# A change to a kernel

A Trainium2 kernel in Tile. Each change is traced through the code before it is run; then its result is given, and at the end why.

## The reference

~~~python
import numpy as np
import jax
import jax.numpy as jnp
def _softmax(x, axis=-1):
    return jax.nn.softmax(x, axis=axis)
def _gelu(x):
    return jax.nn.gelu(x, approximate=True)
def _silu(x):
    return jax.nn.silu(x)
def _sigmoid(x):
    return jax.nn.sigmoid(x)
def _layernorm(x, axis=-1, eps=1e-05):
    m = jnp.mean(x, axis=axis, keepdims=True)
    v = jnp.var(x, axis=axis, keepdims=True)
    return (x - m) / jnp.sqrt(v + eps)
def _scatter_add(tgt, idx, src, axis=0):
    return tgt.at[idx].add(src)
def _segment_sum(src, seg, n):
    return jax.ops.segment_sum(src, seg, n)
kernel_name = 'mk_gnn_preln_d1_gnn_r8_ca77dd'
def setup_inputs(seed: int=0):
    np.random.seed(seed)
    _w = jnp.asarray
    def _rec_inputs():
        import jax
        import jax.numpy as jnp
        _gk = jax.random.key(seed)
        x = -0.000202 + 1 * jax.random.normal(jax.random.fold_in(_gk, 1), (6250, 128), jnp.float32)
        src = jax.random.randint(jax.random.fold_in(_gk, 2), (200000,), 0, 6250, jnp.int32)
        dst = jnp.minimum((6250 * jax.random.uniform(jax.random.fold_in(_gk, 3), (200000,)) ** 2.0).astype(jnp.int32), 49999)
        _o = jnp.argsort(dst, stable=True)
        src = src[_o]
        dst = dst[_o]
        edge_attr_20 = jax.random.uniform(jax.random.fold_in(_gk, 11), (200000, 20), jnp.float32, 0.0, 1)
        edge_weight1 = jax.random.uniform(jax.random.fold_in(_gk, 13), (200000, 1), jnp.float32, 0.0, 1)
        return (x, src, dst, edge_attr_20, edge_weight1)
    x, src, dst, edge_attr_20, edge_weight1 = _rec_inputs()
    def _L0_gnn_setup():
        import jax, jax.numpy as jnp
        import numpy as np
        N_ATOMS = 6250
        N_PAIRS = 200000
        F = 128
        NF = 128
        RBF = 20
        LOG2 = float(np.log(2.0))
        def shifted_softplus(x):
            return jax.nn.softplus(x) - LOG2
        key = jax.random.key(seed)
        ks = jax.random.split(key, 12)
        inv = lambda n: 1.0 / np.sqrt(n)
        return {'atomic_embedding': jax.random.normal(ks[0], (N_ATOMS, F), jnp.float32), 'pair_indices': jax.random.randint(ks[1], (2, N_PAIRS), 0, N_ATOMS, jnp.int32), 'f_ij': jax.random.uniform(ks[2], (N_PAIRS, RBF), jnp.float32), 'f_ij_cutoff': jax.random.uniform(ks[3], (N_PAIRS, 1), jnp.float32), 'W_in': jax.random.normal(ks[4], (F, NF), jnp.float32) * inv(F), 'W_f1': jax.random.normal(ks[5], (RBF, NF), jnp.float32) * inv(RBF), 'b_f1': jnp.zeros((NF,), jnp.float32), 'W_f2': jax.random.normal(ks[6], (NF, NF), jnp.float32) * inv(NF), 'b_f2': jnp.zeros((NF,), jnp.float32), 'W_o1': jax.random.normal(ks[7], (NF, F), jnp.float32) * inv(NF), 'b_o1': jnp.zeros((F,), jnp.float32), 'W_o2': jax.random.normal(ks[8], (F, F), jnp.float32) * inv(F), 'b_o2': jnp.zeros((F,), jnp.float32)}
    _L0_gnn_all = _L0_gnn_setup()
    _L0_gnn_in = {k: v for k, v in _L0_gnn_all.items() if k in ('W_in', 'W_f1', 'b_f1', 'W_f2', 'b_f2', 'W_o1', 'b_o1', 'W_o2', 'b_o2')}
    del _L0_gnn_all
    return {'x': x, 'src': src, 'dst': dst, 'edge_attr_20': edge_attr_20, 'edge_weight1': edge_weight1, 'L0_gnn_W_in': _L0_gnn_in['W_in'], 'L0_gnn_W_f1': _L0_gnn_in['W_f1'], 'L0_gnn_b_f1': _L0_gnn_in['b_f1'], 'L0_gnn_W_f2': _L0_gnn_in['W_f2'], 'L0_gnn_b_f2': _L0_gnn_in['b_f2'], 'L0_gnn_W_o1': _L0_gnn_in['W_o1'], 'L0_gnn_b_o1': _L0_gnn_in['b_o1'], 'L0_gnn_W_o2': _L0_gnn_in['W_o2'], 'L0_gnn_b_o2': _L0_gnn_in['b_o2']}
def reference(x, src, dst, edge_attr_20, edge_weight1, L0_gnn_W_in, L0_gnn_W_f1, L0_gnn_b_f1, L0_gnn_W_f2, L0_gnn_b_f2, L0_gnn_W_o1, L0_gnn_b_o1, L0_gnn_W_o2, L0_gnn_b_o2):
    import jax
    import jax.numpy as jnp
    def _L0_gnn_ref(atomic_embedding, pair_indices, f_ij, f_ij_cutoff, W_in, W_f1, b_f1, W_f2, b_f2, W_o1, b_o1, W_o2, b_o2):
        import jax, jax.numpy as jnp
        import numpy as np
        N_ATOMS = 6250
        N_PAIRS = 200000
        F = 128
        NF = 128
        RBF = 20
        LOG2 = float(np.log(2.0))
        def shifted_softplus(x):
            return jax.nn.softplus(x) - LOG2
        idx_i = pair_indices[0]
        idx_j = pair_indices[1]
        x = atomic_embedding @ W_in
        W_ij = shifted_softplus(f_ij @ W_f1 + b_f1) @ W_f2 + b_f2
        W_ij = W_ij * f_ij_cutoff
        x_ij = x[idx_j] * W_ij
        out = jax.ops.segment_sum(x_ij, idx_i, num_segments=N_ATOMS)
        return shifted_softplus(out @ W_o1 + b_o1) @ W_o2 + b_o2
    edge_index = jnp.stack([src, dst])
    h = jnp.maximum(_layernorm(x, axis=-1), 0.0)
    x = x + _L0_gnn_ref(h, edge_index, edge_attr_20, edge_weight1, L0_gnn_W_in, L0_gnn_W_f1, L0_gnn_b_f1, L0_gnn_W_f2, L0_gnn_b_f2, L0_gnn_W_o1, L0_gnn_b_o1, L0_gnn_W_o2, L0_gnn_b_o2)
    return x
_drawn_inputs = setup_inputs
def setup_inputs(seed=0):
    import zlib
    import numpy as np
    out = dict(_drawn_inputs(seed))
    spreads = {'L0_gnn_b_f1': (0.0, 0.1),
     'L0_gnn_b_f2': (0.0, 0.1),
     'L0_gnn_b_o1': (0.0, 0.1),
     'L0_gnn_b_o2': (0.0, 0.1)}
    factors = {}
    for name, (base, spread) in spreads.items():
        noise = np.random.default_rng([zlib.crc32(name.encode()), seed]).standard_normal(out[name].shape)
        drawn = base * np.exp(spread * noise) if base else spread * noise
        out[name] = jnp.asarray(drawn.astype(out[name].dtype))
    for name, factor in factors.items():
        out[name] = (out[name] * factor).astype(out[name].dtype)
    return out
~~~

## The kernel

This version passes the check below. Parts that the changes do not touch are left out, as marked.

~~~python
from contextlib import ExitStack
import concourse.bass as bass
import concourse.tile as tile
from concourse import mybir
from concourse._compat import with_exitstack
F32 = mybir.dt.float32
BF16 = mybir.dt.bfloat16
I32 = mybir.dt.int32
I16 = mybir.dt.int16
F16 = mybir.dt.float16
AF = mybir.ActivationFunctionType
ALU = mybir.AluOpType
AX = mybir.AxisListType
PSUM = bass.MemoryType.PSUM
DRAM = bass.MemoryType.DRAM
SP = mybir.EngineType.SP
EPS = 1e-5
P = 128
SC = 1024
SEG = 512
GRP = 16
CAP = 32
OVC = 64
SLOTS = GRP * CAP + OVC
MP0 = 12
MPGAPS = (2,)
RND = 8
PREP_GAP = 9
TAIL_AHEAD = 5
WIN = 21
WSEG = 256
HB = 64
NR = 3 * WIN
NACC = 4
FPARTS = ((0, 3), (3, 2), (5, 1))
KZ, KX, KS = 64, 106, 108
ZROWS = (64, 43, 22)
# ... lines 38 to 43 stand in the diff
SW = 16
LEARLY = 16
LLATE = 15
LCAP = 7
# ... lines 48 to 54 stand in the diff
    NP = x.shape[0]
    NB, RB, BE = fS.shape
    NSC = dstr.shape[0]
    EP = NSC * SC
    KN = RB + 1
    KF = 6 * RB
    K1 = KF + 3
    FE = RB * BE // P
    HALF = NSC // 2
    NCH = -(-n_edges // P)
    NQ = -(-NCH // 4)
    NPT = NP // P
    groups = node_groups(NP)
    tgroups = [(g * 512, min(4, (NP - g * 512) // P)) for g in range(-(-NP // 512))]
    NG = len(groups)
    XEARLY = min(RND, len(tgroups))
    pl = Plan(NQ)
    NI = len(pl.items)
    caps = base_caps(NP, NQ)
# ... lines 74 to 78 left out
    NS = len(pl.sq)
    LB, LE = listed(NS)
    CE = min(128, EP // P)
    CB = min(4 * NS + 64, EP // P)
# ... lines 83 to 86 left out
    for n, (kind, q) in enumerate(pl.items):
        if kind == "S":
# ... lines 89 to 98 left out
    cp = ctx.enter_context(tc.tile_pool(name="cp", bufs=1))
    dp = ctx.enter_context(tc.tile_pool(name="dp", bufs=1, space=DRAM))
    edge = ctx.enter_context(ExitStack())
    ld = edge.enter_context(tc.tile_pool(name="ld", bufs=3))
    wk = edge.enter_context(tc.tile_pool(name="wk", bufs=2))
# ... lines 104 to 110 left out
    reld = dp.tile([NSC, SC], BF16, name="reld")
    src16 = dp.tile([NSC, SC], I16, name="src16")
    fsd = dp.tile([NB, 3, RB * BE], BF16, name="fsd")
    dropd = dp.tile([P, EP // P], BF16, name="dropd")
    con = cp.tile([P, 16], F32, name="con")
    fmax = cp.tile([P, NB + len(pl.rounds)], F32, name="fmax")
# ... lines 117 to 120 left out
    fst = {}
# ... lines 122 to 172 left out
    def xt_load(g):
        o, T = groups[g]
# ... lines 175 to 178 left out
    def prep_stat(g):
        o, T = groups[g]
        bn = wk.tile([P, 4, 6], F32, tag="bn", name="bn", bufs=1)
        mv = wk.tile([P, 4, 2], F32, tag="mv", name="mv", bufs=1)
        for t in range(T):
            nc.vector.bn_stats(bn[:, t], pst[g]["x"][:, t])
        for t in range(T):
            nc.vector.bn_aggr(mv[:, t], bn[:, t])
# ... lines 187 to 189 left out
    def prep_rs0(g):
        T = groups[g][1]
# ... lines 192 to 195 left out
    def prep_norm(g):
        o, T = groups[g]
# ... lines 198 to 208 left out
    def prep_tp(g):
        T = groups[g][1]
# ... lines 211 to 214 left out
    def prep_relu(g):
        T = groups[g][1]
# ... lines 217 to 219 left out
    def prep_mm(g):
        T = groups[g][1]
        xps = ps.tile([P, 4, P], F32, tag="B", name="xps", bufs=4)
        for t in range(T):
            nc.tensor.matmul(xps[:, t, :], pst[g]["h"][:, t, :], win_sb, start=True, stop=True)
        pst[g]["xs"] = xps
    def prep_x1(g):
        T = groups[g][1]
        x3 = wk.tile([P, 2, 3, P], BF16, tag="x3", name="x3", bufs=1)
        nc.scalar.copy(x3[:, :T, 0], pst[g]["xs"][:, :T])
        pst[g]["x3"] = x3
    def prep_rm(g):
        T = groups[g][1]
        rm = wk.tile([P, 2, P], F32, tag="rm", name="rm", bufs=1)
        nc.vector.tensor_tensor(rm[:, :T], pst[g]["xs"][:, :T], pst[g]["x3"][:, :T, 0], op=ALU.subtract)
        pst[g]["rm"] = rm
    def prep_x2(g):
        T = groups[g][1]
        nc.scalar.copy(pst[g]["x3"][:, :T, 1], pst[g]["rm"][:, :T])
    def prep_x3(g):
        o, T = groups[g]
# ... lines 241 to 247 stand in the diff
                          pst[g]["x3"][:, :T])
        del pst[g]
    def fb_load(b):
        t_ = ld.tile([P, FE], F32, tag="fb", name="fb", bufs=2)
        nc.sync.dma_start(t_, fS[b].rearrange("r e -> (r e)").rearrange("(p e) -> p e", p=P))
        fst[b] = {"f": t_}
    def fb_1(b):
        f3 = wk.tile([P, 3, FE], BF16, tag="f3", name="f3", bufs=2)
        nc.scalar.copy(f3[:, 0], fst[b]["f"])
        fst[b]["f3"] = f3
    def fb_2(b):
        nc.vector.tensor_reduce(fmax[:, b:b + 1], fst[b]["f"], axis=AX.X, op=ALU.max, apply_absolute_value=True)
        fr = wk.tile([P, FE], F32, tag="fr", name="fr", bufs=1)
        nc.vector.tensor_tensor(fr, fst[b]["f"], fst[b]["f3"][:, 0], op=ALU.subtract)
        fst[b]["fr"] = fr
    def fb_3(b):
        nc.scalar.copy(fst[b]["f3"][:, 1], fst[b]["fr"])
# ... lines 265 to 270 stand in the diff
        s = q // 2
        _, regs = nc.values_load_multi_w_load_instructions(
            base_i[s % HALF:s % HALF + 1, s // HALF, 2 * (q % 2):2 * (q % 2) + 2], engines=[SP], min_val=0,
            max_val=caps[s], skip_runtime_bounds_check_because="clamped on the chip to [0, top]")
        return regs
    def load_pair(k):
        qs = pl.sq[2 * k:2 * k + 2]
        n = len(qs) * SEG
        ft = fts[k % len(fts)]
        b, o = k * SC // BE, k * SC % BE
        for g, m in FPARTS:
            nc.sync.dma_start(ft[g * RB:(g + m) * RB, :n],
                              fsd[b, :m].rearrange("g (r e) -> (g r) e", r=RB)[:, o:o + n])
        rb = ld.tile([P, SEG], BF16, tag="rb", name="rb")
        wn = ld.tile([P, 2, P], BF16, tag="wn", name="wn")
        for j, q in enumerate(qs):
            s, o = q // 2, q % 2 * SEG
            nc.sync.dma_start(rb[j * HB:(j + 1) * HB], reld[s:s + 1, o:o + SEG].to_broadcast([HB, SEG]))
            for c, reg in enumerate(bases(q)):
                nc.sync.dma_start(wn[j * HB:j * HB + NR, c, :], tab[bass.ds(reg * 3, NR), :])
        loads[k] = (ft, rb, wn)
    def load_win(q):
        wn = wk.tile([P, 3, P], BF16, tag="wb", name="wb", bufs=pl.nwin)
        for h, reg in enumerate(bases(q)):
            o = KZ + h * WIN
            nc.sync.dma_start(wn[o:o + WIN], tab[bass.ds(reg * 3, NR), :].rearrange("(r k) f -> r k f", k=3))
# ... lines 297 to 299 left out
    def rows3(z, ft):
        for k, n in enumerate(ZROWS):
# ... lines 302 to 304 left out
    def s1_pe(n):
# ... lines 306 to 308 left out
        if kind == "S":
            k, j = divmod(pl.so[q], 2)
            nc.tensor.matmul(z, ws, loads[k][0][:K1, j * SEG:(j + 1) * SEG], start=True, stop=True)
        elif kind == "B":
# ... lines 313 to 315 left out
            for j, _ in enumerate(rows3(z, ft)):
# ... lines 317 to 329 left out
    def s1_oh(n):
        kind, q = pl.items[n]
        if kind != "S":
            return
        k, j = divmod(pl.so[q], 2)
        if j == 0:
            rb = loads[k][1]
            oh = wk.tile([P, 512], BF16, tag="oh", name="oh")
            v = slice(0, len(pl.sq[2 * k:2 * k + 2]) * HB)
            nc.vector.tensor_scalar(oh[v], rb[v], rowid[v], None, op0=ALU.is_equal)
# ... lines 340 to 342 left out
    def sb_load(k):
        t_ = ld.tile([P, SC], I16, tag="sb", name="sb", bufs=4)
        for j, q in enumerate(pl.sq[2 * k:2 * k + 2]):
            s, o = q // 2, q % 2 * SEG
            nc.sync.dma_start(t_[:, j * SEG:(j + 1) * SEG], src16[s:s + 1, o:o + SEG].to_broadcast([P, SEG]))
        sbs[k] = t_
    def summed(n):
        kind, q = pl.items[n]
        return kind == "V" or kind == "S" and not LB <= pl.so[q] < LE
    def s1_eq(n):
# ... lines 353 to 356 left out
        if kind == "S":
            k, j = divmod(pl.so[q], 2)
            c = 4 * pl.so[q]
            nc.vector.tensor_tensor(eq, sbs[k][:, j * SEG:(j + 1) * SEG].rearrange("p (c i) -> p c i", c=4),
                                    srcT_sb[:, c:c + 4].unsqueeze(2).to_broadcast([P, 4, P]), op=ALU.is_equal)
        else:
            nc.vector.tensor_tensor(eq, vq[q]["row"].rearrange("p (c i) -> p c i", c=4),
                                    vq[q]["ex"][:, :, 2:3].to_broadcast([P, 4, P]), op=ALU.is_equal)
# ... lines 365 to 368 left out
    def l_eq(k):
        n = 2 * k
        eq = wk.tile([P, 8, P], BF16, tag="eq", name="eql", bufs=3)
        nc.vector.tensor_tensor(eq, sbs.pop(k).rearrange("p (c i) -> p c i", c=8),
                                srcT_sb[:, n * 4:n * 4 + 8].unsqueeze(2).to_broadcast([P, 8, P]), op=ALU.is_equal)
# ... lines 374 to 400 left out
    def l_index(w):
# ... lines 402 to 408 left out
        nc.vector.tensor_scalar(bad, row, float(P), None, op0=ALU.is_gt)
# ... lines 410 to 414 left out
        ji = sp_.tile([P, 4 * SW], I32, tag="lji", name="lji", bufs=2)
# ... lines 416 to 437 left out
    def l_take(w):
        nc.vector.tensor_reduce(idl[:, w:w + 1], lst.pop(("lid", w))[:, 0:2], axis=AX.X, op=ALU.add)
    def l_load(j):
        t_ = wk.tile([P, NACC, P], F32, tag="f3", name="lm", bufs=2)
# ... lines 442 to 445 left out
    def l_start(j):
        lst["L", j] = {}
    def l_dg(j):
        dg = wk.tile([P, P], F32, tag="dg", name="ldg", bufs=1)
        nc.scalar.mul(dg, idt, idl[:, j:j + 1])
        lst["L", j]["dg"] = dg
    def l_same(j):
        eq = wk.tile([P, P], F32, tag="oeq", name="leq", bufs=1)
        nc.vector.tensor_scalar(eq, lst["L", j].pop("row")[:, :P], idl[:, j:j + 1], None, op0=ALU.is_equal)
        lst["L", j]["eq"] = eq
    def l_sum(j):
        t = ps.tile([P, 512], F32, tag="B", name="lsum", bufs=4)
        for k in range(NACC):
            nc.tensor.matmul(t[:, :P], lst["L", j]["eq"], lst["m", j][:, k], start=(k == 0), stop=(k == NACC - 1))
        nc.tensor.matmul(t[:, P:P + 1], lst["L", j]["eq"], wgt, start=True, stop=True)
        lst["L", j]["sum"] = t
    def l_copy(j):
        s = sp_.tile([P, 132], F32, tag="os", name="os", bufs=3)
        nc.scalar.copy(s[:, :P + 1], lst["L", j].pop("sum")[:, :P + 1])
        lst["L", j]["os"] = s
    def l_ji(j):
        jd = sp_.tile([P, 2], F32, tag="ojd", name="ojd", bufs=3)
        nc.vector.tensor_scalar(jd[:, 0:1], idl[:, j:j + 1], trash, None, op0=ALU.subtract)
        nc.vector.scalar_tensor_tensor(jd[:, 1:2], lst["L", j]["os"][:, P:P + 1], wgt2, jd[:, 0:1], op0=ALU.is_lt,
                                       op1=ALU.mult)
        lst["L", j]["jd"] = jd
    def l_row(j):
        t = ps.tile([P, 512], F32, tag="B", name="lrw", bufs=4)
        nc.tensor.matmul(t[:, :P], onesf, lst["L", j]["dg"], start=True, stop=True)
        lst["L", j]["row"] = t
    def l_int(j):
        ji = sp_.tile([P, 1], I32, tag="oji", name="oji", bufs=2)
        nc.scalar.activation(ji, lst["L", j]["jd"][:, 1:2], AF.Identity, bias=trash)
        lst["L", j]["ji"] = ji
    def l_scatter(j):
        scatter(lst["L", j]["os"][:, :P], lst["L", j]["ji"][:, 0:1])
    def nchunks(n):
        kind, q = pl.items[n]
        return min(4, NCH - 4 * q) if kind == "S" else RND // 2
    def s2_pe_x(n):
        kind, q = pl.items[n]
        j = pl.so[q] % 2 if kind == "S" else 1
# ... lines 488 to 495 left out
        if kind == "S":
# ... lines 497 to 500 left out
        elif kind == "V":
            for j, e in enumerate(pl.rounds[q]):
# ... lines 503 to 510 left out
    def s2_copy(n):
# ... lines 512 to 515 left out
        for c in range(4):
            v = late["c", q // CQ][:, 4 * (q % CQ) + c:4 * (q % CQ) + c + 1] if kind == "S" else vq[q]["ex"][:, c, 0:1]
# ... lines 518 to 555 left out
    def s3_idx(n):
# ... lines 557 to 561 left out
        if kind == "S":
            g, j = divmod(pl.so[q], 4)
            if late.get("jg") != g:
                late["jg"] = g
                late["jd"] = sp_.tile([P, 16], F32, tag="jd", name="jd", bufs=2)
                n16 = min(16, 4 * NS - 16 * g)
# ... lines 568 to 574 left out
    def s3_ji(n):
        if not summed(n):
            return
        ji = sp_.tile([P, 4], I32, tag="ji", name="ji")
        nc.scalar.activation(ji, st[n]["jf"], AF.Identity, bias=trash)
        st[n]["ji"] = ji
    def acc_of(k):
        if k < K1_END:
            return 0
        if k < K2_END:
            return k % 2
        if k < K3_END:
            return k % 3
        if k < RET:
            return k % 4
        return 1 + k % 3
    sc_n = [0]
    def scatter(s, ji, rows=ACC_R):
        k = acc_of(sc_n[0])
        sc_n[0] += 1
# ... lines 595 to 619 stand in the diff
        nc.vector.tensor_tensor(fr, rk[r]["fn"], sts[r % 2][:, :, 1:1 + KN], op=ALU.subtract)
        rk[r]["fr"] = fr
    def nat_3(r):
        nc.scalar.copy(sts[r % 2][:, :, 1 + KN:1 + 2 * KN], rk[r]["fr"])
    def nat_4(r):
        t = sts[r % 2]
        nc.vector.tensor_tensor(t[:, :, 1 + 2 * KN:KZ], rk[r]["fr"], t[:, :, 1 + KN:1 + 2 * KN], op=ALU.subtract)
    def nat_win(r):
        t = sts[r % 2]
# ... lines 629 to 635 stand in the diff
            nc.vector.tensor_tensor(o, rel[:, :, h].unsqueeze(3).to_broadcast([P, RND, 2, WIN]),
                                    iot[:, :WIN].unsqueeze(1).unsqueeze(1).to_broadcast([P, RND, 2, WIN]), op=ALU.is_equal)
    def rank_group(r):
        qs = pl.rounds[r]
        nc4 = 4 * len(qs)
        srcf = wk.tile([P, RND, 4], F32, tag="srcf", name="srcf", bufs=1)
        srcf = srcf.rearrange("p j c -> p (j c)")
        o = 4 * (NS + RND * r)
        nc.vector.tensor_copy(srcf, srcT_sb[:, o:o + 4 * RND])
        n = [P, nc4, GRP - 1]
        nc.vector.tensor_tensor(ge[:, :nc4, 1:GRP], srcf.unsqueeze(2).to_broadcast(n),
                                thr.unsqueeze(1).to_broadcast(n), op=ALU.is_ge)
        G = wk.tile([P, 4 * RND, GRP], BF16, tag="G", name="G", bufs=1)
        nc.vector.tensor_tensor(G[:, :nc4], ge[:, :nc4, :GRP], ge[:, :nc4, 1:], op=ALU.subtract)
        cnt = wk.tile([P, 4 * RND], F32, tag="cnt", name="cnt", bufs=1)
        nc.vector.tensor_reduce(cnt[:, :nc4], ge[:, :nc4, 1:GRP], axis=AX.X, op=ALU.add)
        loc = wk.tile([P, 4 * RND], F32, tag="loc", name="loc", bufs=1)
        nc.vector.scalar_tensor_tensor(loc[:, :nc4], cnt[:, :nc4], float(-GN), srcf, op0=ALU.mult, op1=ALU.add)
        nc.vector.tensor_scalar(sts[r % 2][:, :, KX], loc[:, :nc4], float(-(GN // 2)), None, op0=ALU.add)
        nc.vector.tensor_copy(sts[r % 2][:, :, KX + 1], cnt[:, :nc4])
        rk[r].update(G=G[:, :nc4], cnt=cnt[:, :nc4], n=nc4)
    def before_me(ps_t, src, w):
        n = src.shape[1]
# ... lines 659 to 663 left out
    def rank_count(r):
        n = rk[r]["n"]
        t = ps.tile([P, 512], F32, tag="B", name="rkp", bufs=4)
        before_me(t[:, :n * GRP], rk[r]["G"].rearrange("p x g -> p (x g)"), GRP)
        rk[r]["ps"] = t
    def rank_own(r):
        n = rk[r]["n"]
        pr = wk.tile([P, 4 * RND, GRP], F32, tag="pr", name="pr", bufs=1)[:, :n]
        nc.vector.tensor_tensor(pr, rk[r]["ps"][:, :n * GRP].rearrange("p (x g) -> p x g", g=GRP), rk[r]["G"],
                                op=ALU.mult)
        rank = wk.tile([P, 4 * RND], F32, tag="rank", name="rank", bufs=1)[:, :n]
        nc.vector.tensor_reduce(rank, pr, axis=AX.X, op=ALU.add)
        ov = wk.tile([P, 4 * RND], BF16, tag="ov", name="ov", bufs=1)[:, :n]
        nc.vector.tensor_scalar(ov, rank, float(CAP), None, op0=ALU.is_ge)
        rk[r]["rank"], rk[r]["ov"] = rank, ov
    def rank_over(r):
        t = ps.tile([P, 512], F32, tag="B", name="rko", bufs=4)
        before_me(t[:, :rk[r]["n"]], rk[r]["ov"], 1)
        rk[r]["po"] = t
    def rank_slot(r):
        n = rk[r]["n"]
        po = rk[r]["po"][:, :n]
        ov = rk[r]["ov"]
        a = wk.tile([P, 4 * RND], F32, tag="ra", name="ra", bufs=1)[:, :n]
        nc.vector.scalar_tensor_tensor(a, rk[r]["cnt"], float(CAP), rk[r]["rank"], op0=ALU.mult, op1=ALU.add)
# ... lines 689 to 696 left out
        o = 4 * (NS + RND * r)
        nc.vector.tensor_copy(dropT[:, o:o + n], tn)
        rk[r] = {"pos": pos}
    def perm_oh(q):
        r, j = divmod(pl.bo[q], RND)
        pm = wk.tile([P, 4, SLOTS], BF16, tag="pm", name="pm", bufs=1)
        for c in range(4):
            nc.vector.tensor_scalar(pm[:, c], iot[:, :SLOTS], rk[r]["pos"][:, 4 * j + c:4 * j + c + 1], None,
# ... lines 705 to 759 left out
    def unit_oh(r, s, h):
        qs = pl.rounds[r]
        for q in qs[:RND // 2] if h == 0 else qs[RND // 2:]:
# ... lines 763 to 765 left out
    def unit_pe(r, s):
# ... lines 767 to 771 left out
        for j in range(RND):
            for k in range(3):
                for g in range(4):
                    v = slice(g * CAP, (g + 1) * CAP)
# ... lines 776 to 778 left out
    def unit_evac(r, s):
        for g, t in enumerate(un.pop((r, s))):
# ... lines 781 to 801 left out
    def x_load(g):
        o, T = tgroups[g]
        xts[g] = bms[(len(pl.rounds) + g // RND) % 2][:, g % RND]
        nc.sync.dma_start(xts[g][:, :T], x[o:o + T * P, :].rearrange("(t p) f -> p t f", p=P))
    def load_idx(s, lo, hi):
        dst_sb = tmp(HALF, hi - lo, I32)
        nc.sync.dma_start(dst_sb, dstr[s * HALF:(s + 1) * HALF, lo:hi])
        src_i = tmp(HALF, hi - lo, I32)
        nc.sync.dma_start(src_i, srcr[s * HALF:(s + 1) * HALF, lo:hi])
        idx[s, lo] = (dst_sb, src_i)
    def c_load(b):
        n = min(4 * CQ, EP // P - 4 * CQ * b)
        t_ = ld.tile([P, 4 * CQ], F32, tag="cb", name="cb", bufs=2)
        nc.sync.dma_start(t_[:, :n], cT[:, 4 * CQ * b:4 * CQ * b + n])
        late["c", b] = t_
    def src_cols(a, b):
        t_ = tmp(P, b - a, I32)
        nc.sync.dma_start(t_, srcT[:, a:b])
# ... lines 820 to 826 left out
    with tc.manual_schedule():
# ... lines 828 to 832 left out
        for i in range(3):
            ft_ = cp.tile([P, SC], BF16, name=f"ft{i}")
# ... lines 835 to 843 left out
        nc.sync.dma_start(win_sb, win_)
        nc.sync.dma_start(w1f, wf1)
        wbf = wk.tile([KZ, P], F32, tag="a", name="wbf")
        nc.sync.dma_start(wbf, wfB)
        self_ = cp.tile([P, 3], F32, name="self")
        nc.scalar.dma_start(self_, sel)
        for a, b in ((0, CE), (4 * NS, CB)):
            src_cols(a, b)
            src_narrow(a, b, nc.gpsimd)
        nc.sync.dma_start(w2, wf2)
        nc.vector.memset(bf, 0.0)
        for b in (0, HB):
            nc.sync.dma_start(bf[b:b + 3], bias[0:1, :].to_broadcast([3, P]))
        c_load(0)
        base_i = cp.tile([HALF, 2, SC // WSEG], I32, name="base_i")
# ... lines 859 to 883 left out
        def rel(s, lo, hi):
            dst_sb = idx[s, lo][0]
            k0, k1 = lo // WSEG, hi // WSEG
            b_ = base_i[:, s, k0:k1]
            nc.vector.tensor_scalar(b_, dst_sb[:, ::WSEG], con[:HALF, 5 + s:6 + s], 0.0, op0=ALU.min, op1=ALU.max)
            rel_f = tmp(HALF, hi - lo, F32)
            nc.vector.tensor_tensor(
                rel_f.rearrange("p (h e) -> p h e", e=WSEG), dst_sb.rearrange("p (h e) -> p h e", e=WSEG),
                b_.unsqueeze(2).to_broadcast([HALF, k1 - k0, WSEG]), op=ALU.subtract)
            rel_b = tmp(HALF, hi - lo, BF16)
            nc.vector.tensor_scalar(rel_b, rel_f, 255.0, None, op0=ALU.min)
            nc.sync.dma_start(reld[s * HALF:(s + 1) * HALF, lo:hi], rel_b)
            return rel_f
        def rel_ext(k, rel_f):
            nc.vector.tensor_reduce(ext[:, k:k + 1], rel_f, axis=AX.X, op=ALU.max)
            nc.vector.tensor_reduce(ext[:, 4 + k:5 + k], rel_f, axis=AX.X, op=ALU.min)
        prep_stat(0)
        prep_rs0(0)
        fb_1(0)
        prep_norm(0)
        prep_tp(0)
        fb_2(0)
        prep_relu(0)
# ... lines 907 to 917 stand in the diff
        split3(ws, w1f, K1, 7, "w1")
        load_pair(0)
        wsb = cp.tile([KZ, 3, P], BF16, name="wsb")
        wr = wk.tile([KZ, P], F32, tag="xc", name="wr")
        nc.vector.tensor_copy(wsb[:, 0], wbf)
        nc.vector.tensor_tensor(wr, wbf, wsb[:, 0], op=ALU.subtract)
        nc.vector.tensor_copy(wsb[:, 1], wr)
        nc.vector.tensor_tensor(wsb[:, 2], wr, wsb[:, 1], op=ALU.subtract)
        selb = cp.tile([P, 3], BF16, name="selb")
        nc.vector.tensor_copy(selb, self_)
        selrow = cp.tile([P, P], BF16, name="selrow")
        nc.vector.tensor_copy(selrow, selb[:, 2:3].to_broadcast([P, P]))
        b2p = cp.tile([P, P], BF16, name="b2p")
        split3(b2p, bf, P, 10, "b2")
        b2rep = cp.tile([P, 4, P], BF16, name="b2rep")
        nc.gpsimd.tensor_copy(b2rep, b2p.unsqueeze(1).to_broadcast([P, 4, P]))
        for j in range(ZR * 4 // 10, ZR):
            zero_piece(nc.gpsimd, 0, j)
# ... lines 936 to 940 left out
        sb_load(0)
        load_pair(1)
        if NB > 1:
            fb_load(1)
        hooks = {}
        def at(i, point, fn, *a):
            hooks.setdefault((i, point), []).append((fn, a))
        def run(i, point):
            for fn, a in hooks.pop((i, point), []):
                fn(*a)
        for k in range(2):
            at(1, "D2", rel_ext, k, rel0[k])
        w = (CE + 4 * NS) // 2
        for i, a, b in ((9, CE, w), (11, w, 4 * NS), (13, CB, CB + (EP // P - CB) // 2), (15, CB + (EP // P - CB) // 2, EP // P)):
            at(i, "L", src_cols, a, b)
            at(i + 1, "D2", src_narrow, a, b, nc.vector)
        for b in range(1, -(-NQ // CQ)):
            at(pl.pos[CQ * b] - CQ // 2, "L", c_load, b)
        def half_load(k):
            load_idx(1, k * SEG, (k + 1) * SEG)
        def half_piece(k):
            lo, hi = k * SEG, (k + 1) * SEG
            r = rel(1, lo, hi)
            src_cast(1, lo, hi, nc.vector)
            rel_ext(2 + k, r)
        for k in range(2):
            at(k + 1, "L", half_load, k)
            at(2 * k + 3, "D2", half_piece, k)
        for j in range(ZR):
            at(Z2[j], "L", zero_piece, nc.sync, 2, j)
        for j in range(ZR):
            at(Z3[j], "L", zero_piece, nc.sync, 3, j)
        for g in range(1, NG):
            t0 = pl.prep(g)
            at(t0 - 3, "L", xt_load, g)
            at(t0 - 1, "D2", prep_stat, g)
            at(t0, "A1", prep_rs0, g)
            at(t0, "D2", prep_norm, g)
            at(t0 + 1, "PE2", prep_tp, g)
            at(t0 + 2, "A0", prep_relu, g)
            at(t0 + 2, "PE2", prep_mm, g)
            at(t0 + 3, "A0", prep_x1, g)
# ... lines 983 to 988 stand in the diff
                at(max(0, t0 - 3), "L", fb_load, b)
            at(t0, "A1", fb_1, b)
# ... lines 991 to 996 stand in the diff
            nc.sync.dma_start(bo2b, bias[1:2, :].to_broadcast([P, P]))
            nc.sync.dma_start(bo1_sb, bo1c)
            nc.sync.dma_start(wo1_sb, wo1)
            nc.sync.dma_start(wo2_sb, wo2)
        def late_bias():
            nc.vector.tensor_scalar(nbo1, bo1_sb, -1.0, None, op0=ALU.mult)
            bb = wk.tile([P, 1, P], F32, tag="rm", name="bb", bufs=1)
            nc.vector.tensor_copy(bb[:, 0], bo1_sb.to_broadcast([P, P]))
            bps = ps.tile([P, 4, P], F32, tag="B", name="bps", bufs=4)
            nc.tensor.matmul(bps[:, 0], bb[:, 0], wo2_sb, start=True, stop=True)
            late["bps"] = bps
        def late_add():
            nc.vector.tensor_tensor(bo2b, bo2b, late["bps"][:, 0], op=ALU.add)
        def bound_abs():
            t_ = wk.tile([K1, P], F32, tag="h", name="wabs", bufs=1)
            nc.scalar.activation(t_, w1f, AF.Abs)
            v_ = wk.tile([K1, P], F32, tag="rm", name="wsel", bufs=1)
            nc.vector.tensor_copy(v_, con[:K1, 15:16].to_broadcast([K1, P]))
# ... lines 1015 to 1019 left out
        def bound_max():
            nc.vector.tensor_reduce(zcol[:, 0:1], late["gps"][:, :P], axis=AX.X, op=ALU.max)
        def large_own():
            nc.vector.tensor_reduce(zcol[:, 1:2], fmax, axis=AX.X, op=ALU.max)
# ... lines 1024 to 1047 left out
        def x_bias(g):
            T = tgroups[g][1]
            v = xts[g][:, :T]
            nc.vector.tensor_tensor(v, v, bo2b.unsqueeze(1).to_broadcast([P, T, P]), op=ALU.add)
# ... lines 1052 to 1059 left out
        at(mid, "L", late_loads)
        at(mid + 6, "PE2", late_bias)
        at(mid + 7, "D0", late_add)
        for g in range(XEARLY):
            at(pl.done + 1 + g // 2, "L", x_load, g)
            at(pl.done + 5 + g // 2, "D2", x_bias, g)
        r0_at = 0
        for g in range(len(tgroups)):
            i = clear(max(r0_at + 1, ret_at + 5), units)
            r0_at = i
            at(i - 2, "L", r0_load, g)
            at(i, "PE2", r0_tp, g)
            at(i + 1, "D0", r0_add, g)
        for k in range(2, len(pl.sq) // 2 + len(pl.sq) % 2):
            at(pl.ps[2 * k] - SLEAD, "L", load_pair, k)
        for r, qs in enumerate(pl.rounds):
            i = pl.rank[r]
            at(max(0, i - 3), "L", nat_load, r)
# ... lines 1078 to 1090 left out
            for q in qs:
                p, u = pl.pos[q], pl.perm[q]
                assert u - 1 > k + 0, (u, k)
                at(max(0, u - WLEAD + 4), "L", load_win, q)
                at(u - 1, "D2", perm_oh, q)
                at(u, "PE2", permute, q)
                at(u + 1, "A0", perm_out, q)
                at(pl.ext[q], "PE2", b_ext, q)
                at(pl.ext[q] + 1, "D0", b_ext_copy, q)
                at(p, "A0", b_copy, p)
            v = pl.pv[r]
            at(v - 1, "PE2", v_ext, r)
            at(v, "D0", v_ext_copy, r)
            at(v, "PE2", v_row, r)
        for k in range(1, -(-NS // 2)):
            if not LB <= 2 * k < LE:
                at(max(0, pl.ps[2 * k] - 2), "L", sb_load, k)
        for w in range(NW):
            for g in range(4):
                n = LB + SW * (w - 1) + 4 * g
# ... lines 1111 to 1117 stand in the diff
                    at(i, "PE2", l_count, (LB + SW * w) // 4 + g)
                else:
                    at(i + 1, "PE2", l_count, LB // 4 + g, (0,))
                    i += 2
                    at(i, "PE2", l_count, LB // 4 + g, (1,))
                at(i + 1, "D0", l_dup, w, g)
            i += 1
            at(i, "D0", l_scan, w)
            i = clear(i, units)
            at(i, "PE2", l_before, w)
            at(i + 1, "D0", l_index, w)
            assert i + 1 <= pl.ps[LB + SW * w] + 1
            at(i + 2, "D2", l_id, w)
            i = clear(i + 3, units)
            at(i, "PE2", l_place, w)
            at(i + 1, "D0", l_take, w)
            i = clear(wend[w] + 12, units)
            at(i, "L", l_start, w)
# ... lines 1136 to 1139 left out
            at(k - 1, "L", l_load, w)
# ... lines 1141 to 1144 left out
            at(k + 2, "S", l_scatter, w)
        for k in range(NACC):
            for j in range(ZL):
                at((0, 3, 6, 9)[k] + j + 1, "L", zero_list, k, j)
# ... lines 1149 to 1159 left out
        for i in range(max(NI + 7, max(units) + 3, r0_end + 2, lend + 24)):
            run(i, "L")
# ... lines 1162 to 1189 left out
            full[i] = sum(banked.get(fn, 0) for fn, _ in hooks.get((i, "PE2"), [])) > 1
# ... lines 1191 to 1202 left out
            run(i, "S")
# ... lines 1204 to 1206 left out
    nc.vector.tensor_reduce(dmax, dropT, axis=AX.X, op=ALU.max)
# ... lines 1208 to 1214 left out
    nc.vector.tensor_reduce(flag1, fps[:, 0:9], axis=AX.X, op=ALU.max)
    nc.vector.tensor_tensor(flag1, flag1, zcol[0:1, 3:4], op=ALU.max)
    flagi = cp.tile([1, 2], I32, name="flagi")
# ... lines 1218 to 1226 left out
                zero_piece(nc.sync, k, j)
    trips = nc.values_load(flagi[:, 0:1], min_val=0, max_val=NCH, skip_runtime_bounds_check_because="0 or the number of chunks")
    with tc.For_i(0, trips, 1) as ci:
        dcol = wk.tile([P, 1], I32, bufs=1, tag="dcol", name="dcol")
        nc.sync.dma_start(dcol, dstr.rearrange("s (e o) -> (s e) o", o=1)[bass.ds(ci * P, P), :])
        rcol = wk.tile([P, 1], BF16, bufs=1, tag="rcol", name="rcol")
        nc.sync.dma_start(rcol, reld.rearrange("s (e o) -> (s e) o", o=1)[bass.ds(ci * P, P), :])
        scol = wk.tile([P, 1], I32, bufs=1, tag="scol", name="scol")
        nc.sync.dma_start(scol, srcr.rearrange("s (e o) -> (s e) o", o=1)[bass.ds(ci * P, P), :])
        ccol = wk.tile([P, 1], F32, bufs=1, tag="ccol", name="ccol")
        nc.sync.dma_start(ccol, cT[:, bass.ds(ci, 1)])
        xcol = wk.tile([P, 1], BF16, bufs=1, tag="xcol", name="xcol")
        cm = wk.tile([1, 1], I32, bufs=1, tag="cm", name="cm")
        nc.sync.dma_start(cm, cmap[0:1, bass.ds(ci, 1)])
        _, (cr,) = nc.values_load_multi_w_load_instructions(
            cm, engines=[SP], min_val=0, max_val=EP // P - 1,
            skip_runtime_bounds_check_because="a column of the table")
        nc.sync.dma_start(xcol, dropd[:, bass.ds(cr, 1)])
# ... lines 1245 to 1251 stand in the diff
        nc.vector.tensor_copy(fp[:, 1:1 + KN], fn)
        nc.vector.tensor_tensor(fr, fn, fp[:, 1:1 + KN], op=ALU.subtract)
        nc.vector.tensor_copy(fp[:, 1 + KN:1 + 2 * KN], fr)
        nc.vector.tensor_tensor(fp[:, 1 + 2 * KN:], fr, fp[:, 1 + KN:1 + 2 * KN], op=ALU.subtract)
        ftp = ps.tile([P, P], F32, tag="B", name="fftp", bufs=4)
        nc.tensor.matmul(ftp[:KZ], fp, idb, start=True, stop=True)
        ft = wk.tile([P, P], BF16, tag="oh", name="fft")
        nc.scalar.copy(ft[:KZ], ftp[:KZ])
        x3 = wk.tile([P, 3, P], BF16, tag="pm", name="fx3", bufs=1)
        nc.gpsimd.indirect_dma_start(out=x3.rearrange("p k f -> p (k f)"), out_offset=None,
                                     in_=tab.rearrange("(n k) f -> n (k f)", k=3),
                                     in_offset=bass.IndirectOffsetOnAxis(ap=dcol[:, 0:1], axis=0))
        ok = wk.tile([P, 4], F32, bufs=1, tag="ok", name="ok")
        nc.vector.tensor_scalar(ok[:, 0:1], rcol, float(WIN), None, op0=ALU.is_ge)
        nc.vector.tensor_scalar(ok[:, 1:2], rcol, 0.0, None, op0=ALU.is_lt)
        nc.vector.tensor_tensor(ok[:, 2:3], ok[:, 0:1], ok[:, 1:2], op=ALU.add)
        nc.vector.tensor_tensor(ok[:, 2:3], ok[:, 2:3], zcol[:, 3:4], op=ALU.max)
        nc.vector.scalar_tensor_tensor(ok[:, 3:4], ok[:, 2:3], xcol, ccol, op0=ALU.max, op1=ALU.mult)
# ... lines 1270 to 1288 left out
        nc.vector.tensor_tensor(eq, sb, scol.to_broadcast([P, P]), op=ALU.is_equal)
# ... lines 1290 to 1296 left out
        ji = wk.tile([P, 1], I32, bufs=1, tag="fji", name="fji")
        nc.vector.tensor_scalar(ji, dlt[:, 1:2], trash, None, op0=ALU.add)
        nc.gpsimd.indirect_dma_start(out=accs[1][:, :], out_offset=bass.IndirectOffsetOnAxis(ap=ji[:, 0:1], axis=0),
                                     in_=s, in_offset=None, compute_op=ALU.add)
    edge.close()
    la = ctx.enter_context(tc.tile_pool(name="la", bufs=TAIL_AHEAD + 2))
    tk = ctx.enter_context(tc.tile_pool(name="tk", bufs=3))
    pt = ctx.enter_context(tc.tile_pool(name="pt", bufs=2, space=PSUM))
    with tc.manual_schedule():
# ... lines 1306 to 1357 left out
        def x_add(g):
            T = tgroups[g][1]
            v = xts[g][:, :T]
            nc.vector.tensor_tensor(v, v, bo2b.unsqueeze(1).to_broadcast([P, T, P]), op=ALU.add)
# ... lines 1362 to 1399 left out
class Plan:
    def __init__(self, nq):
# ... lines 1402 to 1406 left out
        self.rounds = [bs[k:k + RND] for k in range(0, len(bs), RND)]
        self.bo = {q: n for n, q in enumerate(bs)}
        self.sq = [q for q in range(nq) if q not in self.bo]
        self.so = {q: n for n, q in enumerate(self.sq)}
        items, due, v = [], 0, 0
        for q in range(nq):
            b = q in self.bo
            items.append(("B" if b else "S", q))
# ... lines 1415 to 1421 left out
        self.pos = {q: n for n, (k, q) in enumerate(items) if k != "V"}
        self.pv = {r: n for n, (k, r) in enumerate(items) if k == "V"}
# ... lines 1424 to 1427 left out
        for r, qs in enumerate(self.rounds):
            e = self.pos[qs[-1]]
            if r + 1 < len(self.rounds):
                ks = [e + UFIRST + USTEP * s for s in range(4)]
                assert all(kind(k) == "B" and kind(k + 1) == "S" for k in ks), (r, [(kind(k), kind(k + 1)) for k in ks])
# ... lines 1433 to 1435 left out
            for s, k in enumerate(ks):
# ... lines 1437 to 1439 left out
        for n, (k, _) in enumerate(items):
            if k == "V" or k == "S" and not lb <= self.so[_] < le:
# ... lines 1442 to 1447 left out
            ok = [u for u in range(max(p - PLEAD, prev + 1), p - 2) if u not in self.units and u >= MP0 - 3]
            u = min(ok, key=lambda u: (load.get(u, 0) > 3, u))
            load[u] = load.get(u, 0) + 2
            self.perm[q] = prev = u
            self.ext[q] = next(e for e in range(u + 1, p - 1) if e not in self.units)
            load[self.ext[q]] = load.get(self.ext[q], 0) + 1
        self.rank = [self.perm[qs[0]] - 7 for qs in self.rounds]
        self.rank[0] = max(self.rank[0], 2)
        self.nwin = 14
        self.nf = 5
        self.nex = 26
    def prep(self, g):
        return clear(7 + PREP_GAP * (g - 1), set(self.units), 2) - 1
def listed(ns):
    k = (ns - LEARLY - LLATE) // SW
    b = (ns - LLATE - SW * k) // 4 * 4
    return b, b + SW * k
def clear(i, busy, n=1):
# ... lines 1466 to 1476 stand in the diff
def base_caps(n, nq):
    pl = Plan(nq)
    groups = node_groups(n)
    at = {}
    for k, q in enumerate(pl.sq):
        at[q] = pl.ps[k // 2 * 2] - SLEAD
    for q in pl.bo:
        at[q] = pl.perm[q] - WLEAD + 4
# ... lines 1485 to 1491 stand in the diff
    import numpy as np
    p = "L0_gnn_"
    x = np.asarray(inputs["x"])
    src, dst = np.asarray(inputs["src"]), np.asarray(inputs["dst"])
    f, c = np.asarray(inputs["edge_attr_20"]), np.asarray(inputs["edge_weight1"])
    n, e = x.shape[0], src.shape[0]
    rb = f.shape[1]
    be = BLK * SC
    np_ = -(-n // P) * P
    ep = -(-e // be) * be
    pad = ep - e
    nq = -(-(-(-e // P)) // 4)
    pl = Plan(nq)
    order = pl.sq + [q for r in pl.rounds for q in r] + list(range(nq, ep // P // 4))
    cols = np.array([4 * q + c for q in order for c in range(4)])
    cmap = np.empty(ep // P, np.int32)
    cmap[cols] = np.arange(ep // P)
    xp = np.pad(x, ((0, np_ - n), (0, 0)))
    fp = np.pad(f, ((0, pad), (0, 0)))
    cpad = np.pad(c[:, 0], (0, pad))
    srcp = np.concatenate([src, (np.arange(pad) * (n // P) % n).astype(src.dtype)])
    dstp = np.pad(dst, (0, pad), mode="edge")
    n_sc = ep // SC
    caps = np.zeros(n_sc, np.float32)
# ... lines 1516 to 1523 stand in the diff
    sel[KX + 1, 2] = np_ // GRP
    lane = np.arange(P)
    con = np.zeros((P, 16), np.float32)
    con[:, 0] = lane % HB // 3
    con[:, 1] = np.power(3.0, 63.0 - lane)
    con[:, 2] = 2.0 * con[:, 1]
    con[:, 3] = np_ + lane
    con[:, 4] = 0.5
    con[:, 13] = lane
    con[:, 14] = np_ // GRP // 2 - con[:, 3]
    con[:6 * rb, 15] = 1.0 / 6
    con[6 * rb:6 * rb + 3, 15] = 1.0 / 3
    con[:n_sc // 2, 5] = caps[:n_sc // 2]
    con[:n_sc // 2, 6] = caps[n_sc // 2:]
    part = np.array([0, 0, 0, 1, 1, 2])
    for r in range(6 * rb + 3):
        con[r, 7 + (part[r // rb] if r < 6 * rb else r - 6 * rb)] = 1.0
    for r in range(3):
        con[r, 10 + r] = con[HB + r, 10 + r] = 1.0
    idt = np.eye(P).astype(np.float32)
    wf1, bf1 = np.asarray(inputs[p + "W_f1"]), np.asarray(inputs[p + "b_f1"])
    return {
        "x": xp,
        "fS": fs,
        "fN": fn,
        "cT": cpad.reshape(-1, P).T,
# ... lines 1550 to 1556 stand in the diff
        "wfB": np.concatenate([bf1[None]] + [np.pad(wf1, ((0, 1), (0, 0)))] * 3, 0),
        "wf2": np.asarray(inputs[p + "W_f2"]),
        "bias": np.stack([np.asarray(inputs[p + "b_f2"]), np.asarray(inputs[p + "b_o2"])]),
        "bo1": np.asarray(inputs[p + "b_o1"]).reshape(-1, 1),
        "wo1": np.asarray(inputs[p + "W_o1"]),
        "wo2": np.asarray(inputs[p + "W_o2"]),
        "consts": con,
        "sel": sel,
        "ident": idt,
        "cmap": cmap.reshape(1, -1),
    }
def kernel(**inputs):
    import numpy as np
    import concourse.bacc as bacc
    from concourse.bass_utils import run_bass_kernel_spmd
    n_nodes, n_edges = inputs["x"].shape[0], inputs["src"].shape[0]
    nc = bacc.Bacc("TRN2", target_bir_lowering=False, num_devices=1)
    arrays, args = {}, []
    for name, a in _layout(inputs).items():
        a = np.ascontiguousarray(a)
        arrays[f"in_{name}_dram"] = a
        args.append(nc.dram_tensor(f"in_{name}_dram", a.shape, mybir.dt.from_np(a.dtype), kind="ExternalInput").ap())
    args.append(nc.dram_tensor("out_0_dram", (n_nodes, P), F32, kind="ExternalOutput").ap())
    with tile.TileContext(nc) as tc:
        tile_gnn(tc, *args, n_edges)
    r = run_bass_kernel_spmd(nc, [arrays], core_ids=[0])
    return r.results[0]["out_0_dram"]
~~~

## The check

Each version is built for the chip and then run in the instruction-level simulator with its race detector on. The run must end, and the outputs must be finite and agree with the reference within bounds. A version can fail by a data race, a semaphore race, a deadlock, NaN or inf, wrong values, a read of memory that it has not written, or a refusal by the build. The simulator fills memory that was never written with NaN and refuses most reads of bytes that still belong to an earlier tile. Tile gives a tile its slot at its first write; tiles of one tag take their slots in the order in which the code first writes them, while other ready work may be reordered; a deadlock over slots is found when the kernel is built. The race detector takes semaphore waits and drains, with what follows from them, as order. Queue order serves between TensorE's matmuls and transposes, except in the row-tile case below; on another engine it does not order a compute instruction's write after an earlier compute instruction's read, whatever the distance. It also counts as data races, when nothing orders them, two engines on one PSUM bank and 32-partition quadrant, reads included; two matmuls from different row tiles of one tiling mode into one bank and quadrant; and two Pool instructions in which different Q7 cores both read or both write the same 16 partitions, the cores being counted from each operand's start partition. A wait on an engine's compute instruction covers its earlier compute instructions. Most reads of SBUF or PSUM bytes last written under another tensor's name are refused, padding included.

## Change 1, to the kernel above

~~~diff
--- before.py
+++ after.py
@@ -38,6 +38,7 @@
 PLEAD = 7
 WLEAD = 6
 SLEAD = 4
+SBLEAD = 6
 CQ = 16
 EARLY_N = 256
 BLK = 4
@@ -48,7 +49,7 @@
 UFIRST, USTEP = 5, 4
 ZMAX = 60.0
 @with_exitstack
-def tile_gnn(ctx: ExitStack, tc: tile.TileContext, x, fS, fN, cT, srcT, srcr, dstr, dstT, base0, win_, wf1, wfB, wf2,
+def tile_gnn(ctx: ExitStack, tc: tile.TileContext, x, fS, fN, cT, srcT, srcr, dstr, base0, win_, wf1, wfB, wf2,
              bias, bo1c, wo1, wo2, consts, sel, ident, cmap, out, n_edges):
     nc = tc.nc
     N = out.shape[0]
@@ -241,7 +242,6 @@
         w = T * P
         x3 = pst[g]["x3"]
         nc.vector.tensor_tensor(x3[:, :T, 2], pst[g]["rm"][:, :T], x3[:, :T, 1], op=ALU.subtract)
-        tab_write(g)
     def tab_write(g):
         o, T = groups[g]
         nc.sync.dma_start(tab[o * 3:(o + T * P) * 3, :].rearrange("(t p k) f -> p t k f", t=T, k=3),
@@ -265,6 +265,8 @@
     def fb_4(b):
         f3 = fst[b]["f3"]
         nc.vector.tensor_tensor(f3[:, 2], fst[b]["fr"], f3[:, 1], op=ALU.subtract)
+    def fb_write(b):
+        f3 = fst[b]["f3"]
         nc.sync.dma_start(fsd[b].rearrange("g (p e) -> p g e", p=P), f3)
         del fst[b]
     def bases(q):
@@ -595,25 +597,18 @@
         nc.gpsimd.indirect_dma_start(out=accs[k][:rows, :], out_offset=bass.IndirectOffsetOnAxis(ap=ji, axis=0), in_=s,
                                      in_offset=None, compute_op=ALU.add)
     rk = {}
-    def cols(t, w, q, d, n):
-        v = t[:, w * q:w * (q + d * (n - 1)) + w]
-        return v if n == 1 else bass.AP(v.tensor, v.offset, [v.ap[0], [w * d, n], [1, w]])
     def nat_load(r):
-        fn = wk.tile([P, RND, 4 * KN], F32, tag="fn", name="fn", bufs=1)
-        dn = wk.tile([P, RND, 4], I32, tag="dn", name="dn", bufs=1)
+        fn = wk.tile([P, 4 * RND, KN + 1], F32, tag="fn", name="fn", bufs=1)
+        o = 4 * (NS + RND * r) * (KN + 1)
+        nc.sync.dma_start(fn.rearrange("p x k -> p (x k)"), fN[:, o:o + 4 * RND * (KN + 1)])
         bn_ = wk.tile([P, 2, RND, 2], I32, tag="bn0", name="bn0", bufs=1)
-        for j, dj, q, d, n in runs(pl.rounds[r]):
-            v = slice(j, j + dj * (n - 1) + 1, dj)
-            nc.sync.dma_start(fn[:, v] if n > 1 else fn[:, j], cols(fN, 4 * KN, q, d, n))
-            nc.sync.dma_start(dn[:, v] if n > 1 else dn[:, j], cols(dstT, 4, q, d, n))
-            for k in range(2):
-                nc.sync.dma_start(bn_[:, k, v] if n > 1 else bn_[:, k, j],
-                                  cols(base0[k:k + 1].to_broadcast([P, base0.shape[1]]), 2, q, d, n))
-        rk[r] = {"fn": fn.rearrange("p j (c k) -> p (j c) k", k=KN), "dn": dn, "bn": bn_}
+        nc.sync.dma_start(bn_.rearrange("p k j h -> p (k j h)"),
+                          base0[0:1, 4 * RND * r:4 * RND * (r + 1)].to_broadcast([P, 4 * RND]))
+        rk[r] = {"fn": fn[:, :, :KN], "all": fn, "dn": fn.bitcast(I32)[:, :, KN], "bn": bn_}
     def nat_1(r):
         nc.scalar.copy(sts[r % 2][:, :, 1:1 + KN], rk[r]["fn"])
     def nat_max(r):
-        nc.vector.tensor_reduce(fmax[:, NB + r:NB + r + 1], rk[r]["fn"].rearrange("p x k -> p (x k)"), axis=AX.X,
+        nc.vector.tensor_reduce(fmax[:, NB + r:NB + r + 1], rk[r]["all"].rearrange("p x k -> p (x k)"), axis=AX.X,
                                 op=ALU.max, apply_absolute_value=True)
     def nat_2(r):
         fr = wk.tile([P, 4 * RND, KN], F32, tag="nr", name="nr", bufs=1)
@@ -629,7 +624,7 @@
         b = wk.tile([P, RND, 2], F32, tag="nb", name="nb", bufs=1)
         nc.vector.scalar_tensor_tensor(b, rk[r]["bn"][:, 0], 0.0, rk[r]["bn"][:, 1], op0=ALU.max, op1=ALU.min)
         rel = wk.tile([P, RND, 2, 2], F32, tag="nrel", name="nrel", bufs=1)
-        nc.vector.tensor_tensor(rel.rearrange("p j h c -> p (j h) c"), rk[r]["dn"].rearrange("p j (h c) -> p (j h) c", c=2),
+        nc.vector.tensor_tensor(rel.rearrange("p j h c -> p (j h) c"), rk[r]["dn"].rearrange("p (x c) -> p x c", c=2),
                                 b.rearrange("p j h -> p (j h)").unsqueeze(2).to_broadcast([P, 2 * RND, 2]), op=ALU.subtract)
         for h in range(2):
             o = t.rearrange("p (j h c) k -> p h j c k", h=2, c=2)[:, h, :, :, KZ + h * WIN:KZ + (h + 1) * WIN]
@@ -907,11 +902,13 @@
         prep_mm(0)
         fb_3(0)
         fb_4(0)
+        fb_write(0)
         rel0 = [rel(0, k * SEG, (k + 1) * SEG) for k in range(2)]
         prep_x1(0)
         prep_rm(0)
         prep_x2(0)
         prep_x3(0)
+        tab_write(0)
         for k in range(2):
             src_cast(0, k * SEG, (k + 1) * SEG, nc.gpsimd)
         ws = cp.tile([K1, P], BF16, name="ws")
@@ -983,6 +980,7 @@
             at(t0 + 3, "DM", prep_rm, g)
             at(t0 + 3, "A2", prep_x2, g)
             at(t0 + 3, "D2", prep_x3, g)
+            at(t0 + 4, "S", tab_write, g)
         for b in range(1, NB):
             t0 = max(2, pl.ps[b * BE // SEG] - SLEAD - 4)
             if b > 1:
@@ -991,6 +989,7 @@
             at(t0, "D2", fb_2, b)
             at(t0 + 1, "A1", fb_3, b)
             at(t0 + 1, "D2", fb_4, b)
+            at(t0 + 2, "S", fb_write, b)
         busy = units | {pl.prep(g) + k for g in range(1, NG) for k in range(5)}
         mid = clear(NQ // 2, busy, 2) - 6
         def late_loads():
@@ -1111,7 +1110,7 @@
                 i = pl.ps[n] + 2 if w else 6 + 2 * g
                 for k in range(2):
                     kk = (LB + SW * w + 4 * g) // 2 + k
-                    at(max(0, i + k - 2), "L", sb_load, kk)
+                    at(max(0, i + k - SBLEAD), "L", sb_load, kk)
                     at(i + k, "DM", l_eq, kk)
                 if w:
                     i = clear(i + 2, units)
@@ -1245,7 +1244,7 @@
         sb = wk.tile([P, P], I32, bufs=1, tag="oeq", name="fsb")
         nc.sync.dma_start(sb, srcr.rearrange("s e -> (s e)")[bass.ds(ci * P, P)].unsqueeze(0).to_broadcast([P, P]))
         fn = wk.tile([P, KN], F32, tag="fn", name="ffn", bufs=1)
-        nc.sync.dma_start(fn, fN[:, bass.ds(ci * KN, KN)])
+        nc.sync.dma_start(fn, fN[:, bass.ds(cr * (KN + 1), KN)])
         fr = wk.tile([P, KN], F32, tag="nr", name="ffr", bufs=1)
         fp = wk.tile([P, KZ], BF16, tag="oh", name="ffp")
         nc.vector.memset(fp[:, 0:1], 1.0)
@@ -1466,11 +1465,6 @@
     while any(i + k in busy for k in range(n)):
         i += 1
     return i
-def runs(qs):
-    for step in (1, 2, 3):
-        if all(qs[k + 2 * step] - qs[k + step] == qs[k + step] - qs[k] for k in range(len(qs) - 2 * step)):
-            return [(j, step, qs[j], qs[j + step] - qs[j], len(qs[j::step])) for j in range(step)]
-    return [(j, 1, q, 1, 1) for j, q in enumerate(qs)]
 def node_groups(n):
     first = min(EARLY_N, n)
     return [(0, first // P)] + [(o, min(2, (n - o) // P)) for o in range(first, n, 256)]
@@ -1485,7 +1479,7 @@
     caps = []
     for s in range(-(-nq // 2)):
         i = min(at[q] for q in (2 * s, 2 * s + 1) if q in at)
-        ready = min([groups[g][0] for g in range(1, len(groups)) if pl.prep(g) + 3 >= i] or [n])
+        ready = min([groups[g][0] for g in range(1, len(groups)) if pl.prep(g) + 4 >= i] or [n])
         caps.append(ready - WIN)
     return caps
 def _layout(inputs):
@@ -1516,8 +1510,10 @@
     caps[:-(-nq // 2)] = base_caps(np_, nq)
     sq = np.array(pl.sq + [nq - 1] * (-len(pl.sq) % (be // SEG)))
     fs = fp.reshape(-1, SEG, rb)[sq].reshape(-1, be, rb).transpose(0, 2, 1)
-    fn = np.concatenate([fp, cpad[:, None]], 1).reshape(-1, P, rb + 1).transpose(1, 0, 2).reshape(P, -1)
-    base0 = np.stack([dstp[::WSEG], np.repeat(caps, SC // WSEG).astype(dstp.dtype)])
+    fn = np.concatenate([fp, cpad[:, None], dstp.astype(np.int32).view(np.float32)[:, None]], 1)
+    fn = fn.reshape(-1, P, rb + 2)[cols].transpose(1, 0, 2).reshape(P, -1)
+    base0 = np.stack([dstp[::WSEG], np.repeat(caps, SC // WSEG).astype(dstp.dtype)]).reshape(2, -1, 2)
+    base0 = np.concatenate([base0[:, qs].reshape(-1) for qs in pl.rounds])[None]
     sel = np.zeros((P, 3), np.float32)
     sel[[rb + 1, 2 * rb + 2, 3 * rb + 3], 0] = 1.0
     sel[KX, 1:] = 1.0
@@ -1550,7 +1546,6 @@
         "srcT": srcp.reshape(-1, P)[cols].T,
         "srcr": srcp.reshape(-1, SC),
         "dstr": dstp.reshape(-1, SC),
-        "dstT": dstp.reshape(-1, P).T,
         "base0": base0,
         "win": np.asarray(inputs[p + "W_in"]),
         "wf1": np.concatenate([wf1] * 6 + [bf1[None]] * 3, 0),
~~~

### Trace

1. The diff, hunk by hunk.
   - `SBLEAD = 6` is added.
   - `dstT` leaves the signature.
   - `prep_x3` no longer calls `tab_write`.
   - `fb_4` is split: the DMA into `fsd[b]` moves to `fb_write`.
   - `nat_load` becomes two DMAs: `fn` [128, 32, 22] with dst as its last column, and `bn0` from a one-row `base0`. Tag "dn" goes, and `nat_max` and `nat_win` read the new views.
   - The prologue calls `fb_write(0)` and `tab_write(0)`.
   - Hooks are added: `tab_write` at t0 + 4 "S" and `fb_write` at t0 + 2 "S".
   - Listed `sb_load` (tag "sb", 4 slots) moves from lead 2 to lead 6.
   - The fallback loop reads `fN` at `cr * (KN + 1)`.
   - `runs` goes.
   - `base_caps` uses `prep + 4`.
   - `_layout` reorders `fN` and `base0` and drops `dstT`.

2. Arguments. Both the signature and the dictionary lose `dstT` between `dstr` and `base0`, so positions agree. Whether hidden lines still use it cannot be told.

3. Does `fN` hold what `nat_load` expects? RB = 20, KN = 21, row width 22. EP = 49·4096 = 200704, so there are 1568 chunks.
   - The host indexes by `cols`, which is the listing of `pl.sq` and then the rounds. Round r therefore starts at chunk 4·(NS + 8r), matching `o = 4 * (NS + RND * r) * (KN + 1)`. The 32 chunks give 704 columns.
   - The bits of int32 dst, viewed as fp32, survive a plain same-dtype DMA. `fn.bitcast(I32)[:, :, KN]` is [128, 32], split to [128, 16, 2], the shape of `rel` merged.
   - `nat_max` also takes these words as fp32. Integers below 6250 are tiny subnormals, so the maximum is unaffected. This is consistent.

4. `base0`: reshaped to (2, 392, 2), then `base0[:, qs].reshape(-1)` gives k, j, h order, 32 values per full round. `bn_` is [P, 2, 8, 2], flattened in the same order. The lifetime of `fn` now reaches `nat_win`, as that of `bn0` already did from the same load. No new holding pattern arises.

5. Fallback. `cmap[cols] = arange`, so `cr` is the listed position of chunk ci. The largest start is 1567·22 = 34474, plus 21 columns, below 34496. `cr` lives on SP and the DMA is issued on SP after it is loaded. In bounds.

6. `tab_write` at t0 + 4 "S". The tile `x3` has one slot. The next group writes it about nine steps later, after the write in code. `base_caps` counts a group as ready only if `prep + 4 < i`, so its "S" write lies in a step before the "L" load of step i. The clamp moved with the write.

7. Listed `sb_load`, window 0: `l_eq` at steps 6 to 13, loads now at 0 to 7. Four slots must also serve the regular loads at `ps[2k] - 2`. Can this cycle? With `s1_eq(n)` one step after n, the pair loaded at step 4 gets a slot by step 6 and is read at 7, so it drains. With `s1_eq(n)` in step n ahead of "DM", pair 3 would wait for `l_eq` behind its own reader. The lines fixing that order, 1162 to 1189, are left out. It remains only a possibility.

8. `fb_write`: is `fsd[b]` written before `load_pair` reads it? In general `t0 = max(2, pl.ps[b * BE // SEG] - SLEAD - 4)`. The write is at t0 + 2 "S" and the first read at `pl.ps[2 * k] - SLEAD` "L". Without the clamp these are steps ps - 6 and ps - 4, in the right order. The clamp matters for b = 1: BE = 4·1024 = 4096 and BE // SEG = 8, so `ps[8]` decides.

9. What is `ps[8]`? A B item at position p needs a u with `u >= MP0 - 3` = 9 in a range ending before p - 2, so p is at least 12. V items are due from B rounds. Items 0 to 11 are therefore S, and by its use `ps` gives positions of S items, so ps[8] = 8. Then t0 = max(2, 0) = 2.
   - `fb_1` and `fb_2` run at step 2, `fb_3` and `fb_4` at step 3, and `fb_write(1)` at step 4 "S".
   - `at(pl.ps[2 * k] - SLEAD, "L", load_pair, k)` with k = 4 gives step 4 "L".
   - In `load_pair(4)`, b = 4·1024 // 4096 = 1 and o = 0, so it reads `fsd[1, :m]`.

10. Which comes first in step 4? The loop body begins with `run(i, "L")`, and `run(i, "S")` stands over forty lines later. So the code reads `fsd[1]` before any instruction has written that block; only `fsd[0]` was written in the prologue. The old code wrote it from `fb_4` at step 3 "D2", ahead of step 4.
    - Can Tile's dependency tracking repair it? It orders accesses by the traced sequence, so the later write becomes a write after a read. The read gains no wait on it.
    - A middle block, say with ps = 100, has its write at step 94 and read at 96, so it is sound. The last block behaves the same. Only b = 1 is inverted.

11. Consequence. Three DMAs bring 512 or 1024 columns of never-written DRAM into `ft`, and `s1_pe(8)` multiplies them. The simulator fills such bytes with NaN.

12. Weighing. The layout changes agree, and `tab_write` is covered by its clamp. The slot cycle of step 7 is only possible. The read of `fsd[1]` ahead of its first write follows from the code order on every schedule and comes early, at step 4. The forecast is a failure by reading memory not yet written, with NaN as its visible trace.

Verdict before the run: it reads memory that it has not written, or goes out of bounds (chance of passing: 7 in 100).

### Result

The version produced NaN or inf.

~~~text
NonfiniteError: fsd_79 has 61440 nan elements, 100%
~~~

## Trying a fix

Steps 8 to 10 found this: `fsd[1]` is read at step 4 "L" and written at step 4 "S". The message's 61440 elements match the first part of `FPARTS`, 3 · 20 rows · 1024 columns, in `load_pair(4)`; 100% NaN means none was written.

~~~diff
--- before.py
+++ after.py
@@ -990,5 +990,5 @@
             at(t0 + 1, "A1", fb_3, b)
             at(t0 + 1, "D2", fb_4, b)
-            at(t0 + 2, "S", fb_write, b)
+            at(t0 + 2, "L", fb_write, b)
         busy = units | {pl.prep(g) + k for g in range(1, NG) for k in range(5)}
         mid = clear(NQ // 2, busy, 2) - 6
~~~

`run` keeps registration order, and the `fb_write` hook is registered before the `load_pair` hooks. At step 4 "L" the block is therefore written first, after `fb_4` at step 3 "D2"; later blocks are written at ps - 6, before ps - 4. No tile or space is added. SP now waits for `fb_4` earlier, but only on a preceding step. The build already got past the "sb" slots. A value fault hidden by the NaN in the new `fN` or `base0` layout remains the main risk. Chance of passing: 86 in 100.

The patched version passed the check.

The run confirms that writing block 1 ahead of `load_pair(4)` in step 4 "L" removes the NaN, and that the check finds no second fault behind it; the patched version was not run on a chip. The patch cures the fault and adds no wait beyond the needed one. It gives up the "S" phase for every block, though only block 1 needed that, yet keeps `fb_write` a step after `fb_4`. The order now rests on registration: in step 4 the `fb_write` hook of block 1 must stay registered ahead of that of `load_pair(4)`.

## Why change 1 failed

The deciding rule is that a read gains no wait on a write that the code issues later, and in the simulator DRAM never written holds NaN. Before the change the DMA stood inside `fb_4`, in step 3 "D2", a step ahead of the read.

A chip (not run) would be harmed too: pair 4 would take whatever DRAM held as edge features, so the result would likely be wrong.

The trace in hindsight. Steps 8 to 10 decided the case and hold. Step 11 left the width at 512 or 1024 columns; the message settles 1024 for the first DMA. It also spoke of `s1_pe(8)`, but the message names `fsd_79` itself, so that matmul need not have been reached. Step 9's `ps[8]` = 8 rested partly on left-out Plan lines, and the failing and passing runs agree with it. Step 7's slot cycle rested on the left-out loop lines; the patched version keeps `SBLEAD` and builds, so that doubt is settled as no fault. Step 2's doubt about hidden uses of `dstT` closes the same way.

To carry over. When a DRAM write is moved to a later phase of a hand-ordered schedule, recompute its step and phase against the first reader for the block whose start step is clamped, not only for a middle block.
